# A change to a kernel

A Trainium2 kernel in raw Bass. Each change is traced through the code before it is run; then its result is given, and at the end why.

## The inputs

From the reference program:

~~~python
kernel_name = 'mk_decoder_preln_d1_seqx_r4_25f238'
~~~

The reference program's inputs, by name, type and shape:

~~~text
x: float32 [16, 128, 512]
ctx_2048: float32 [16, 128, 512]
mask_BxS2_bk0: bool [16, 128]
L0_attn_Wq: float32 [512, 512]
L0_attn_bq: float32 [512]
L0_attn_Wk: float32 [512, 512]
L0_attn_bk: float32 [512]
L0_attn_Wv: float32 [512, 512]
L0_attn_bv: float32 [512]
L0_attn_Wo: float32 [512, 512]
L0_attn_bo: float32 [512]
L0_attn_alibi_slopes: float32 [16]
L0_ffn_gate_w: float32 [512, 1536]
L0_ffn_up_w: float32 [512, 1536]
L0_ffn_down_w: float32 [1536, 512]
L0_ffn_gate_scale: float32 [1536]
L0_ffn_up_scale: float32 [1536]
L0_ffn_down_scale: float32 [512]
~~~

## The kernel

This version passes the check below. Parts that the changes do not touch are left out, as marked.

~~~python
from contextlib import ExitStack
import concourse.bass as bass
from concourse import mybir
B, S, D, H, F = 16, 128, 512, 16, 1536
HD = D // H
P = 128
KT = D // P
GT = 4
G = B // GT
TG = GT * S
HG = H // 4
FT = F // P
# ... lines 13 to 31 left out
Q_BANK, K_BANK, S_BANK, C_BANK, E_BANK = 0, 1, 2, 6, 7
PT_BANK, XS_BANK, T2_BANK, RO_BANK = 2, 3, 4, 5
F_BANK = 5
# ... lines 35 to 43 left out
FIRST, REST, ALL = slice(0, P), slice(P, D), slice(0, D)
W_PARTS = ((0, FIRST), (1, FIRST), (0, REST), (1, REST), (2, ALL), (3, ALL))
V_PART, WO_PART = 4, 5
def slabs_at(table, g, hg):
    first = sum(map(sum, table[:g])) + sum(table[g][:hg])
# ... lines 49 to 56 stand in the diff
        def sem(name):
            return ctx.enter_context(nc.semaphore(name))
        bank = [ctx.enter_context(nc.psum_tensor(f"bank{n}", [P, 512], F32)) for n in range(8)]
        def turned(name, shape, where=ctx):
            with ExitStack() as first:
# ... lines 62 to 64 left out
        xn2, xn2_r = turned("xn2", [P, GT, D])
        identity = sb("identity", [P, P], F32R)
        bn = [sb(f"bn{n}", [P, GT, 6], F32) for n in range(2)]
        mv = [sb(f"mv{n}", [P, GT, 2], F32) for n in range(2)]
        var_eps = [sb(f"var_eps{n}", [P, GT], F32) for n in range(2)]
        rstd = [sb(f"rstd{n}", [P, GT], F32) for n in range(2)]
        minus_half = sb("minus_half", [P, GT], F32)
        shift = sb("shift", [P, GT], F32)
        small_c = sb("small_c", [P, 4 * HG + 2 * FT], F32)
        bq_c, bk_c, bv_c, slope_p = (small_c[:, n * HG:(n + 1) * HG] for n in range(4))
        gate_c, up_c = (small_c[:, 4 * HG + n * FT:4 * HG + (n + 1) * FT] for n in range(2))
# ... lines 76 to 93 left out
        slope_part = sb("slope_part", [P, HG], F32)
        in_left = sb("in_left", [P, HG], F32)
        in_right = sb("in_right", [P, HG], F32)
        slope_hi = sb("slope_hi", [P, HG], F32R)
        place_n = sb("place_n", [P, S], F32)
        R_WO, R_XT, R_CT, R_END = 12288, 16384, 20480, 24576
        with ExitStack() as below:
            sb("below_w16", [P, R_XT + 2048], F32, below)
            w16_first = sb("w16_first", [P, W16_FIRST, 2, KT, P], F16, below)
            x16 = sb("x16", [P, KT, TG], F16, below)
            x16_tok = sb("x16_tok", [P, GT, D], F16, below)
        reduced = sb("reduced", [P, R_END], F32R)
        w_hi = reduced[:, 0:6144].rearrange("p (m k n) -> p m k n", m=3, k=KT)
        w_lo = reduced[:, 6144:12288].rearrange("p (m k n) -> p m k n", m=3, k=KT)
        wo_hi = reduced[:, R_WO:R_WO + 2048].rearrange("p (k n) -> p k n", k=KT)
        wo_lo = reduced[:, R_WO + 2048:R_XT].rearrange("p (k n) -> p k n", k=KT)
        xT_hi = reduced[:, R_XT:R_XT + 2048].rearrange("p (k n) -> p k n", k=KT)
        xT_lo = reduced[:, R_XT + 2048:R_CT].rearrange("p (k n) -> p k n", k=KT)
        cT_hi = reduced[:, R_CT:R_CT + 2048].rearrange("p (k n) -> p k n", k=KT)
# ... lines 113 to 118 stand in the diff
            qT = sb("qT", [P, TG], F32, att)
            kT = sb("kT", [P, TG], F32, att)
            bias_l = sb("bias_l", [P, HG, S], F32R, att)
            bias_r = sb("bias_r", [P, HG, S], F32R, att)
            bo_b = sb("bo_b", [P, D], F32, att)
            v = sb("v", [P, GT, D], F32, att)
            probs = sb("probs", [P, 4, GT, S], F32, att)
            ctxT = sb("ctxT", [P, TG], F32, att)
# ... lines 127 to 129 left out
            x2T = sb("x2T", [P, KT, S], F32, att)
            memT_sb = sb("memT_sb", [P, GT, KT, S], F32, att)
# ... lines 132 to 153 left out
        planes_T = xn2[:].rearrange("p i d -> p (i d)").bitcast(BF16)
# ... lines 155 to 157 left out
        x_first_loaded = [sem(f"x_first_loaded{n}") for n in range(GT)]
        x_group_loaded = [sem(f"x_group_loaded{g}") for g in range(G)]
        raw_loaded = [sem(f"raw_loaded{n}") for n in range(len(W_PARTS))]
        small_loaded, bo_loaded, mask_loaded = sem("small_loaded"), sem("bo_loaded"), sem("mask_loaded")
        first_rstd = sem("first_rstd")
        consts_made, identity_made, sums_to_made = sem("consts_made"), sem("identity_made"), sem("sums_to_made")
        part_made, place_made, bits_made, bits_cast = sem("part_made"), sem("place_made"), sem("bits_made"), sem("bits_cast")
        slope_step, bias_made = sem("slope_step"), sem("bias_made")
        w_first_made, w_hi_made, w_lo_made = sem("w_first_made"), sem("w_hi_made"), sem("w_lo_made")
        fuse_c_made = sem("fuse_c_made")
        bn_done, var_ready, eps_added, rstd_ready, xn_ready = (
            [sem(f"{name}{n}") for n in range(2)]
            for name in ("bn_done", "var_ready", "eps_added", "rstd_ready", "xn_ready"))
# ... lines 171 to 176 stand in the diff
        shift_step, shift_made, bv_step = sem("shift_step"), sem("shift_made"), sem("bv_step")
        memT_loaded = [sem(f"memT_loaded{n}") for n in range(GT)]
        mem_loaded = [sem(f"mem_loaded{n}") for n in range(GT)]
        mask_step, mask_ready = sem("mask_step"), sem("mask_ready")
        xs_ready, xs_exped, xs_weight = sem("xs_ready"), sem("xs_exped"), sem("xs_weight")
        mem_hi_made, mem_lo_made, x_pT_hi_made = sem("mem_hi_made"), sem("mem_lo_made"), sem("x_pT_hi_made")
        q_loaded = [sem(f"q_loaded{n}") for n in range(Q_BUFS)]
        q_stored = [sem(f"q_stored{n}") for n in range(Q_BUFS)]
        q_step, q_prepared, q_sum, q_rounded = sem("q_step"), sem("q_prepared"), sem("q_sum"), sem("q_rounded")
        q_over, q_flag, q_flagged, flag_summed = sem("q_over"), sem("q_flag"), sem("q_flagged"), sem("flag_summed")
        gu_loaded = [sem(f"gu_loaded{n}") for n in range(FT)]
        down_loaded, down_late_loaded, down_c_loaded = sem("down_loaded"), sem("down_late_loaded"), sem("down_c_loaded")
        x3_hi_ready, tanh_ready, f_hi_ready, f_lo_ready = (
            sem("x3_hi_ready"), sem("tanh_ready"), sem("f_hi_ready"), sem("f_lo_ready"))
        w16_made = sem("w16_made")
        x16_tok_made, rest_made, plane_made, last_plane_made = (
            sem("x16_tok_made"), sem("rest_made"), sem("plane_made"), sem("last_plane_made"))
        x16_turned, planes_turned, x3_lo_made = sem("x16_turned"), sem("planes_turned"), sem("x3_lo_made")
        y_ready = sem("y_ready")
        y_stored = [sem(f"y_stored{n}") for n in range(2)]
        seat = {}
        seated = [0] * 8
        def wait_filled(e, item):
            b, n = seat[item]
            e.wait_ge(filled[b], n + 1)
            return bank[b]
        def wait_drained(e, item):
            b, n = seat[item]
            e.wait_ge(drained[b], n + 1)
# ... lines 206 to 220 left out
        def _(pe):
# ... lines 222 to 227 left out
            def transposes(dst, src):
                for k in range(KT):
                    ins = pe.transpose(dst[:, k * S:(k + 1) * S].bitcast(F32R), src[:, k * P:(k + 1) * P], identity[:])
                return ins
            def products(dst, pairs):
                for n, (stationary, moving) in enumerate(pairs):
                    ins = pe.matmul(dst, stationary, moving, start=(n == 0), stop=(n == len(pairs) - 1))
# ... lines 235 to 245 stand in the diff
                products(dst[:], [p for k in range(KT) for p in (
                    (xT_hi[:, k, t], w_hi[:, 2, k]), (xT_hi[:, k, t], w_lo[:, 2, k]),
                    (xT_lo[:, k, t], w_hi[:, 2, k]))]).then_inc(done, 1)
            def wo_proj(g, i, b):
                pe.wait_ge(ctx_lo, (g + 1) * HG)
                if g == 0:
                    pe.wait_ge(w_lo_made, WO_PART + 1)
                dst, done = take(("WO", g, i), b)
                t = slice(i * S, (i + 1) * S)
                products(dst[:], [p for k in range(KT) for p in (
                    (cT_hi[:, k, t], wo_hi[:, k]), (cT_hi[:, k, t], wo_lo[:, k]),
# ... lines 257 to 271 stand in the diff
                def part(half, m, w, t, start=False, stop=False):
                    (dst, done), cols = half[m], slice(0, 2 * S) if half is first else slice(2 * S, TG)
                    for k in range(KT):
                        ins = pe.matmul(dst[:, cols], w[:, m, k, FIRST], t[:, k, cols], start=start and k == 0,
                                        stop=stop and k == KT - 1)
                    if stop:
                        ins.then_inc(done, 1)
                pe.wait_ge(xT_hi_ready, 2)
                pe.wait_ge(w_first_made, 1)
                part(first, 0, w_hi, xT_hi, start=True)
                turn_x(0, 3, S_BANK + 3)
                pe.wait_ge(w_hi_made, 1)
                part(first, 1, w_hi, xT_hi, start=True)
                for i in range(2):
                    wait_drained(pe, ("N", 0, i))
                for m in range(2):
                    part(first, m, w_hi, xT_lo)
# ... lines 289 to 291 left out
                pe.wait_ge(xT_hi_ready, GT)
# ... lines 293 to 296 left out
                for i in range(2, GT):
                    wait_drained(pe, ("N", 0, i))
                for m in range(2):
                    part(second, m, w_hi, xT_lo, stop=True)
            def scores(g, hg):
                dst = [take(("S", g, hg, j), S_BANK + j) for j in range(4)]
                if g == 0 and hg < 2:
                    pe.wait_ge(bias_made, 2 * HG if hg else 2)
# ... lines 305 to 309 left out
                wait_drained(pe, ("K", g, hg))
                for i in range(GT):
# ... lines 312 to 315 left out
                    for j in range(4):
                        rows = slice(HD * j, HD * (j + 1))
                        ins = pe.matmul(dst[j][0][:, t], kT[rows, t], qT[rows, t], start=False, stop=(i == GT - 1))
                        if i == GT - 1:
                            ins.then_inc(dst[j][1], 1)
            def context(g, hg):
                m = g * HG + hg
                ctx_out, done = take(("C", g, hg), C_BANK)
# ... lines 324 to 327 left out
                for i in range(GT):
                    for j in range(4):
                        rows = slice(HD * j, HD * (j + 1))
                        ins = pe.matmul(sums[rows, 0:S], sums_to[:, i, :], probs[:, j, i, :], start=(i == 0),
                                        stop=(i == GT - 1))
                ins.then_inc(sums_done, 1)
                for i in range(GT):
# ... lines 335 to 337 left out
                    for j in range(4):
                        rows = slice(HD * j, HD * (j + 1))
                        col = hg * P + HD * j
                        ins = pe.matmul(ctx_out[rows, t], v[:, i, col:col + HD], probs[:, j, i, :], start=True, stop=True)
                ins.then_inc(done, 1)
            def cross(g, k, readout=RO_BANK):
                if 0 <= k - 3 < GT:
                    i = k - 3
                    dst, done = take(("RO", g, i), readout)
# ... lines 347 to 350 left out
                if 0 <= k - 2 < GT:
                    i = k - 2
                    dst, done = take(("PT", g, i), PT_BANK)
                    pe.wait_ge(xs_exped, g * GT + i + 1)
                    pe.transpose(dst[:, 0:S].bitcast(F32R), x_sc_r[:, i % 2, :], identity[:]).then_inc(done, 1)
                if 0 <= k - 1 < GT:
                    i = k - 1
                    dst, done = take(("XS", g, i), XS_BANK)
# ... lines 359 to 361 left out
                if k < GT:
                    dst, done = take(("T2", g, k), T2_BANK)
                    pe.wait_ge(xn_ready[1], g * GT + k + 1)
                    transposes(dst, xn2_r[:, k, :]).then_inc(done, 1)
            def gate_up(g, f, banks):
# ... lines 367 to 377 left out
                if g == 0:
                    for w, name in ((0, "G"), (1, "U")):
                        dst, done = take((name, g, f), banks[w])
# ... lines 381 to 384 left out
                for n, high in enumerate((f % 2 == 0, f % 2 == 1)):
                    for w, name in ((0, "G"), (1, "U")):
                        if n == 0:
                            seats.append(take((name, g, f), banks[w]))
                        dst, done = seats[w]
                        for k in range(KT):
                            weight, part = (w16[f][:, w, k], x16) if high else (gu_w[:, PLACES[f], w, k], cT_lo)
                            ins = pe.matmul(dst[:], weight, part[:, k], start=(n + k == 0), stop=(n == 1 and k == KT - 1))
                        if n == 1:
                            ins.then_inc(done, 1)
            def turn_x3(g, i, b):
                dst, done = take(("T3", g, i), b)
                pe.wait_ge(xn_ready[1], lane_two(g) * GT + i + 1)
                transposes(dst, xn2_r[:, i, :]).then_inc(done, 1)
            def down(g, i, b, first=0, last=FT):
                if first == 0:
                    take(("D", g, i), b)
                dst, done = bank[b], filled[b]
                t = slice(i * S, (i + 1) * S)
                for f in range(first, last):
# ... lines 405 to 408 left out
                    for n, part in enumerate((f_hi, f_lo)):
                        ins = pe.matmul(dst[:], part[:, f, t], down_q[:, f], start=(f + n == 0), stop=(f + n == FT))
                if last == FT:
                    ins.then_inc(done, 1)
            def bias_through():
                dst, done = take(("BO",), PT_BANK)
                pe.wait_ge(bv_step, KT)
                pe.matmul(dst[:], ones[:], ctxT[:], start=True, stop=True).then_inc(done, 1)
            def flag_sum():
                dst, done = take(("F",), F_BANK)
                pe.wait_ge(flag_summed, 1)
                pe.matmul(dst[:, 0:1], ones[:], flag[:], start=True, stop=True).then_inc(done, 1)
# ... lines 421 to 429 left out
            for g in range(G):
# ... lines 431 to 434 left out
                qk_proj("K", g, 1)
                if g >= 2:
                    cross(g - 2, 3)
                for i in range(GT):
                    v_proj(g, i, (C_BANK, E_BANK, Q_BANK, K_BANK)[i])
                    if g == 0 and i == 2:
                        bias_through()
                    if g >= 2 and i != 2:
                        cross(g - 2, (4, 5, None, 6)[i], RO_BANK if i < 3 else Q_BANK)
# ... lines 444 to 446 left out
                qk_proj("K", g, 2)
                if g:
                    for i in range(GT):
                        wo_proj(g - 1, i, (C_BANK, E_BANK, Q_BANK, K_BANK)[i])
                context(g, 1)
# ... lines 452 to 460 stand in the diff
                if g < G - 1:
                    qk_proj("Q", g + 1, 0)
                    if g:
                        cross(g - 1, 0)
                    qk_proj("K", g + 1, 0)
# ... lines 466 to 501 left out
        def _(sp):
            x_t = x.rearrange("b s d -> s b d")
            def weights(n):
                m, cols = W_PARTS[n]
                sp.dma_start(raw[m].rearrange("p (k n) -> p k n", k=KT)[:, :, cols],
                             wT[m].rearrange("(k p) n -> p k n", p=P)[:, :, cols]).then_inc(raw_loaded[n], 16)
            for i in range(GT):
                sp.dma_start(x_res[:, i, :], x_t[:, i, :]).then_inc(x_first_loaded[i], 16)
            sp.dma_start(small_c[:], small).then_inc(small_loaded, 16)
# ... lines 511 to 515 left out
            sp.dma_start(bo_b[:], bo.partition_broadcast(P)).then_inc(bo_loaded, 16)
            weights(WO_PART)
            sp.dma_start(mask_u8[:].rearrange("p b s -> p (b s)"), mask.partition_broadcast(P)).then_inc(mask_loaded, 16)
            def load_slab(n):
# ... lines 520 to 522 left out
                if n >= Q_BUFS:
                    sp.wait_ge(*stored(n - Q_BUFS))
                    sp.wait_ge(q_over, n - Q_BUFS + 1)
                if n < GU_SLABS:
                    src = (gate_w, up_w)[n % 2].rearrange("(k p) (f m) -> f p k m", p=P, m=P)[n // 2]
                    sp.dma_start(dst.rearrange("p (k m) -> p k m", k=KT), src).then_inc(q_loaded[n % Q_BUFS], 16)
                else:
                    src = down_w.rearrange("(f p) n -> f p n", p=P)[n - GU_SLABS]
                    sp.dma_start(dst, src).then_inc(q_loaded[n % Q_BUFS], 16)
# ... lines 532 to 537 stand in the diff
                else:
                    sp.wait_ge(w_lo_made, WO_PART + 1)
                sp.dma_start(memT_sb[:, i], memT[g * GT + i].rearrange("(k p) m -> p k m", p=P)).then_inc(memT_loaded[i], 16)
            def load_mem(g, i):
                if g:
                    wait_filled(sp, ("RO", g - 1, i))
                sp.dma_start(mem_sb[:, i, :], mem[g * GT + i]).then_inc(mem_loaded[i], 16)
            def load_gate_up(f):
                for n in (2 * f, 2 * f + 1):
                    sp.wait_ge(*stored(n))
                sp.dma_start(gu_w[:, PLACES[f]].rearrange("p w k n -> p w (k n)").bitcast(F32),
# ... lines 549 to 551 left out
            for m in range(G - 1):
                sp.wait_ge(w_lo_made, m + 3)
                sp.dma_start(x_res[:, GT * (m + 1):GT * (m + 2), :], x_t[:, GT * (m + 1):GT * (m + 2), :])\
                    .then_inc(x_group_loaded[m + 1], 16)
            def slab_steps(slabs):
# ... lines 557 to 565 stand in the diff
                        wait_filled(sp, ("V", g, GT - 1))
                        for f in range(4):
                            load_gate_up(f)
                    if hg == (0 if g == G - 1 else 1) and g:
                        for i in range(GT):
# ... lines 571 to 573 left out
                    if g == G - 1 and hg == 3:
                        wait_filled(sp, ("K", g, HG - 1))
                        for f in range(4, FT):
                            load_gate_up(f)
                    slab_steps(slabs)
            slab_steps(slabs_after(ROUNDED))
# ... lines 580 to 583 left out
            for n in range(SLABS - Q_BUFS, SLABS):
                sp.wait_ge(*stored(n))
            wait_filled(sp, ("WO", G - 1, GT - 1))
            sp.dma_start(down_q[:, 0:DOWN_FIRST].bitcast(F32),
                         quantized[GU_SLABS:GU_SLABS + DOWN_FIRST].rearrange("f p n -> p f n")).then_inc(down_loaded, 16)
            wait_filled(sp, ("XS", G - 1, GT - 1))
            sp.dma_start(down_c[:], down_s.partition_broadcast(P)).then_inc(down_c_loaded, 16)
            wait_filled(sp, ("U", 0, FT - 1))
            sp.dma_start(down_q[:, DOWN_FIRST:].bitcast(F32),
                         quantized[GU_SLABS + DOWN_FIRST:].rearrange("f p n -> p f n")).then_inc(down_late_loaded, 16)
            def turn_tokens(g):
                sp.wait_ge(last_plane_made, GT * (g - 1))
                sp.dma_start_transpose(out=planes_T.rearrange("p (n s) -> p n s", s=S),
                                       in_=planes(g).rearrange("p i w d -> p (i w d)")).then_inc(planes_turned, 16)
                sp.wait_ge(x16_tok_made, GT * (g - 1))
                wait_filled(sp, ("U", g - 1, FT - 1))
                for i in range(GT):
                    sp.dma_start_transpose(out=x16[:, :, i * S:(i + 1) * S], in_=x16_tok[:, i, :]).then_inc(x16_turned, 16)
            for t in range(B):
                if t in (GT, 2 * GT):
                    turn_tokens(t // GT + 1)
                sp.wait_ge(y_ready, t + 1)
                sp.dma_start(out[t], y_sb[:, t % 2, :]).then_inc(y_stored[t % 2], 16)
            sp.wait_ge(y_stored[0], 16 * B // 2)
            sp.wait_ge(y_stored[1], 16 * B // 2)
        @block.gpsimd
        def _(pool):
# ... lines 611 to 622 left out
            def norm_scale(lane, n):
                added = n + (1 if lane else GT)
                pool.wait_ge(var_ready[lane], n * GT + GT)
# ... lines 626 to 628 left out
                pool.tensor_tensor(rstd[lane][:], var_eps[lane][:], minus_half[:], ALU.pow).then_inc(rstd_ready[lane], 1)
            def low_part(g, hg):
                m = g * HG + hg
                pool.wait_ge(ctx_hi, m + 1)
                pool.tensor_tensor(cT_lo[:, hg, :], ctxT[:], cT_hi[:, hg, :].bitcast(F32), ALU.subtract)\
                    .then_inc(ctx_lo, 1)
            def causal(g, hg, pairs=(0, 2)):
                for j in pairs:
                    pool.wait_ge(exped, (g * HG + hg) * 2 + j // 2 + 1)
# ... lines 638 to 640 left out
            def round_slabs(slabs):
                for n in slabs:
# ... lines 643 to 646 left out
                    pool.tensor_tensor(w, w, m, ALU.subtract).then_inc(q_rounded, 1)
            def flag_slabs(slabs):
                for n in slabs:
                    if n >= GU_SLABS:
                        w = q_w[:, n % Q_BUFS, :]
# ... lines 652 to 659 stand in the diff
            pool.tensor_scalar(even[:], odd[:], -1.0, 1.0, ALU.mult, ALU.add).then_inc(slope_step, 1)
            pool.tensor_scalar(minus_odd[:], odd[:, 0:1], -1.0, 1.0, ALU.mult, ALU.mult).then_inc(slope_step, 1)
            for i in range(GT):
                pool.wait_ge(eps_added[0], i + 1)
                pool.tensor_tensor(rstd[0][:, i:i + 1], var_eps[0][:, i:i + 1], minus_half[:, i:i + 1], ALU.pow)\
                    .then_inc(first_rstd, 1)
                if i == 2:
                    pool.wait_ge(raw_loaded[0], 16)
                    pool.tensor_copy(w_hi[:, 0, :, FIRST], raw[0].rearrange("p (k n) -> p k n", k=KT)[:, :, FIRST])\
                        .then_inc(w_first_made, 1)
                if i < 2:
                    pool.wait_ge(first_rstd, i + 1)
                    pool.tensor_scalar(shift[:, i:i + 1], mv[0][:, i, 0:1], rstd[0][:, i:i + 1], -1.0, ALU.mult, ALU.mult)\
                        .then_inc(shift_made, 1)
            pool.wait_ge(small_loaded, 16)
            pool.tensor_scalar(slope_hi[:], slope_p[:], 1.0, 1.0, ALU.mult, ALU.mult).then_inc(slope_step, 1)
            pool.wait_ge(slope_step, 3)
            pool.tensor_tensor(slope_lo[:], slope_p[:], slope_hi[:].bitcast(F32), ALU.subtract).then_inc(slope_step, 1)
# ... lines 678 to 680 left out
            pool.tensor_scalar(slope_lo[:], slope_lo[:], odd[:, 1:2], 1.0, ALU.mult, ALU.mult).then_inc(slope_step, 1)
# ... lines 682 to 684 left out
            pool.tensor_scalar(in_left[:], slope_part[:], odd[:, 0:1], 1.0, ALU.mult, ALU.mult).then_inc(slope_step, 1)
            pool.tensor_scalar(in_right[:], slope_part[:], even[:, 0:1], 1.0, ALU.mult, ALU.mult).then_inc(slope_step, 1)
# ... lines 687 to 734 left out
            def ffn_low(g, f):
                pool.wait_ge(f_hi_ready, g * FT + f + 1)
                pool.tensor_tensor(f_lo[:, f, :], fused[:, f % 2, :], f_hi[:, f, :].bitcast(F32),
                                   ALU.subtract).then_inc(f_lo_ready, 1)
# ... lines 739 to 760 left out
        def _(act):
            def weight_high(n):
                m, cols = W_PARTS[n]
                act.wait_ge(raw_loaded[n], 16)
                dst = w_hi[:, m] if m < 3 else wo_hi
                act.activation(dst[:, :, cols], raw[m].rearrange("p (k n) -> p k n", k=KT)[:, :, cols],
                               ACT.Copy).then_inc(w_hi_made, 1)
            def x_high(g, i):
                src = wait_filled(act, ("N", g, i))
                act.activation(xT_hi[:, :, i * S:(i + 1) * S], src[:].rearrange("p (k s) -> p k s", k=KT),
                               ACT.Copy).then_inc(xT_hi_ready, 1)
            def k_out(g, hg):
                src = wait_filled(act, ("K", g, hg))
                act.activation(kT[:], src[:], ACT.Identity, bias=bk_c[:, hg:hg + 1]).then_inc(drain_sem(("K", g, hg)), 1)
            def q_out(g, hg):
                src = wait_filled(act, ("Q", g, hg))
                act.activation(qT[:], src[:], ACT.Identity, bias=bq_c[:, hg:hg + 1]).then_inc(drain_sem(("Q", g, hg)), 1)
# ... lines 778 to 785 stand in the diff
            def tanh(g, hg, j):
                src = wait_filled(act, ("S", g, hg, j))
                act.activation(probs[:, j].rearrange("p i s -> p (i s)"), src[:], ACT.Tanh,
                               scale=1.0 / (float(HD) ** 0.5 * CAP)).then_inc(drain_sem(("S", g, hg, j)), 1)
# ... lines 790 to 797 left out
            def context_high(g, hg):
                if g and hg == 0:
                    wait_filled(act, ("WO", g - 1, GT - 1))
                wait_drained(act, ("C", g, hg))
                act.activation(cT_hi[:, hg, :], ctxT[:], ACT.Copy).then_inc(ctx_hi, 1)
            def flag_slabs(slabs):
                for n in slabs:
# ... lines 805 to 808 left out
                    act.activation(over, w, ACT.Copy, scale=OVERFLOWS).then_inc(q_over, 1)
# ... lines 810 to 815 left out
            def cross_first(g, k):
                if 0 <= k - 2 < GT:
# ... lines 818 to 823 left out
                    act.activation(mem_hi[:], mem_sb[:, i, :], ACT.Copy).then_inc(mem_hi_made, 1)
                    src = wait_filled(act, ("PT", g, i))
                    act.activation(x_pT_hi[:, i % 2, :], src[:, 0:S], ACT.Copy).then_inc(x_pT_hi_made, 1)
# ... lines 827 to 836 left out
            def x2_out(g, k):
                src = wait_filled(act, ("T2", g, k))
                act.activation(x2T[:].rearrange("p k s -> p (k s)"), src[:], ACT.Copy)\
                    .then_inc(drain_sem(("T2", g, k)), 1)
            def norm_first(i):
                act.wait_ge(shift_made, i + 1)
                act.activation(xn1[:, i, :], token_tile(0, i), ACT.Identity, bias=shift[:, i:i + 1],
                               scale=rstd[0][:, i:i + 1]).then_inc(xn_ready[0], 1)
# ... lines 845 to 854 left out
            for items in (("Q", "K"), ("Q2", "K2")):
                for name, dst, bias in zip(items, (qT, kT), (bq_c, bk_c)):
                    src, cols = wait_filled(act, (name, 0, 0)), slice(0, 2 * S) if name in "QK" else slice(2 * S, TG)
# ... lines 858 to 860 left out
            for g in range(G):
                flagged = slabs_at(FLAGGED, g, 0)
                if g >= 2:
# ... lines 864 to 868 left out
                    k_out(g, 1)
# ... lines 870 to 873 left out
                else:
# ... lines 875 to 877 left out
                    k_out(g, 1)
                if g:
                    context_high(g - 1, 3)
                else:
                    weight_high(WO_PART)
                for i in range(GT):
                    if i < 3:
                        v_out(g, i)
                        if g >= 2 and i == 0:
# ... lines 887 to 893 stand in the diff
                heads(g, 1, 2)
# ... lines 895 to 914 stand in the diff
                    heads(g, 3, 2)
                    q_out(g + 1, 0)
                    if g:
                        cross(g - 1, 0)
                    k_out(g + 1, 0)
                    if g:
                        cross(g - 1, 1)
                    context_high(g, 2)
                    flag_slabs(slabs_at(FLAGGED, g, 3))
            def x3_high(g):
                for i in range(GT):
                    src = wait_filled(act, ("T3", g, i))
                    act.activation(x16[:, :, i * S:(i + 1) * S], src[:].rearrange("p (k s) -> p k s", k=KT),
                                   ACT.Copy).then_inc(x3_hi_ready, 1)
            def token_high(g, i):
                act.wait_ge(xn_ready[1], lane_two(g) * GT + i + 1)
# ... lines 931 to 934 left out
                act.activation(x16_tok[:, i, :], xn2[:, i, :], ACT.Copy).then_inc(x16_tok_made, 1)
            def token_plane(g, i):
# ... lines 937 to 939 left out
                act.activation(planes(g)[:, i, 0], xn2[:, i, :], ACT.Copy).then_inc(plane_made, 1)
# ... lines 941 to 943 left out
            def high(g, f):
# ... lines 945 to 947 left out
                if g == 0 and f == 2:
                    wait_filled(act, ("C", G - 1, HG - 1))
                if g == 0 and f == 6:
                    act.wait_ge(ctx_lo, G * HG)
# ... lines 952 to 955 left out
                act.activation(f_hi[:, f, :], fused[:, f % 2, :], ACT.Copy).then_inc(f_hi_ready, 1)
# ... lines 957 to 996 left out
        def _(dve):
            def norm_stats(lane, n, i, tile):
                dve.bn_stats(bn[lane][:, i, :], tile).then_inc(bn_done[lane], 1)
            def norm_moments(lane, n):
                for i in range(GT):
                    dve.wait_ge(bn_done[lane], n * GT + i + 1)
                    dve.bn_aggr(mv[lane][:, i, :], bn[lane][:, i, :]).then_inc(var_ready[lane], 1)
            def norm_apply(lane, n, g, tiles=range(GT)):
                dst = (xn1, xn2)[lane]
                if 0 in tiles:
                    dve.wait_ge(rstd_ready[lane], n + lane)
                for i in tiles:
                    dve.tensor_scalar(dst[:, i, :], token_tile(g, i), mv[lane][:, i, 0:1], rstd[lane][:, i:i + 1],
                                      ALU.subtract, ALU.mult).then_inc(xn_ready[lane], 1)
            def x_low(g, i):
                dve.wait_ge(xT_hi_ready, g * GT + i + 1)
                b, _ = seat["N", g, i]
# ... lines 1014 to 1019 stand in the diff
                dve.tensor_tensor(bo_b[:], src[:], bo_b[:], ALU.add).then_inc(drain_sem(("BO",)), 1)
# ... lines 1021 to 1027 stand in the diff
                t = token_tile(g, i)
                dve.wait_ge(bo_added, g * GT + i + 1)
                dve.tensor_tensor(t, src[:], t, ALU.add).then_inc(drain_sem(("WO", g, i)), 1)
                wait_drained(dve, ("WO", g, i))
                norm_stats(1, g, i, t)
            def normalize_context(g, hg):
                m = g * HG + hg
# ... lines 1035 to 1043 left out
                dve.tensor_tensor(ctxT[:], src[:], ctxT[:], ALU.mult).then_inc(drain_sem(("C", g, hg)), 1)
            def masks(g):
# ... lines 1046 to 1051 left out
                dve.tensor_scalar(mask_cap[:], mask_cap[:], UNBOUNDED, -NEG, ALU.mult, ALU.add).then_inc(mask_ready, 1)
            def cross(g, k):
                if 0 <= k - 3 < GT:
# ... lines 1055 to 1060 left out
                    dve.tensor_tensor(x_w[:, n:n + 1], x_rec[:, n:n + 1], valid[:, i:i + 1], ALU.mult).then_inc(xs_weight, 1)
# ... lines 1062 to 1098 left out
            def weight_low(n):
# ... lines 1100 to 1105 left out
                dve.tensor_tensor(lo[:, :, cols], raw[m].rearrange("p (k n) -> p k n", k=KT)[:, :, cols],
                                  hi[:, :, cols].bitcast(F32), ALU.subtract).then_inc(w_lo_made, 1)
# ... lines 1108 to 1112 left out
            for i in range(GT):
# ... lines 1114 to 1116 left out
                dve.bn_aggr(mv[0][:, i, :], bn[0][:, i, :]).then_inc(var_ready[0], 1)
                dve.wait_ge(var_ready[0], i + 1)
                dve.tensor_scalar(var_eps[0][:, i:i + 1], mv[0][:, i, 1:2], EPS, None, ALU.add).then_inc(eps_added[0], 1)
            def norm_late(i):
                dve.wait_ge(first_rstd, i + 1)
                if i == 2:
                    dve.wait_ge(xn_ready[0], 2)
                dve.tensor_scalar(xn1[:, i, :], token_tile(0, i), mv[0][:, i, 0:1], rstd[0][:, i:i + 1],
                                  ALU.subtract, ALU.mult).then_inc(xn_ready[0], 1)
# ... lines 1126 to 1147 left out
            dve.tensor_scalar(half_gate[:], gate_c[:], 0.5, None, ALU.mult).then_inc(fuse_c_made, 1)
            dve.tensor_tensor(fuse_c[:], gate_c[:], up_c[:], ALU.mult).then_inc(fuse_c_made, 1)
            dve.wait_ge(fuse_c_made, 2)
            dve.tensor_scalar(fuse_c[:], fuse_c[:], 0.5, None, ALU.mult).then_inc(fuse_c_made, 1)
            for k in range(KT):
                rows = raw[3][:, k * D:(k + 1) * D]
                if k == 0:
                    dve.wait_ge(raw_loaded[WO_PART], 16)
                    dve.tensor_scalar(ctxT[:], rows, bv_c[:, k:k + 1], None, ALU.mult).then_inc(bv_step, 1)
                else:
                    dve.wait_ge(bv_step, k)
                    dve.scalar_tensor_tensor(ctxT[:], rows, bv_c[:, k:k + 1], ctxT[:], ALU.mult, ALU.add)\
                        .then_inc(bv_step, 1)
            def next_stats(g, tiles=range(GT)):
                if 0 in tiles and g < G:
                    dve.wait_ge(x_group_loaded[g], 16)
# ... lines 1164 to 1169 stand in the diff
                    normalize_context(g - 1, 3)
                if g == 1:
                    prepare_slabs(slabs_at(PREPARED, 0, 3)[1:])
                slabs = slabs_at(PREPARED, g, 0)
                if g >= 2:
# ... lines 1175 to 1182 left out
                else:
                    if g:
                        masks(g - 1)
                    prepare_slabs(slabs[:2])
                    if g == 0:
                        weight_low(WO_PART)
                        bias_out()
# ... lines 1190 to 1204 stand in the diff
                    wo_out(g - 1, 0)
                    prepare_slabs(slabs[1:2])
                    wo_out(g - 1, 1)
                    wo_out(g - 1, 2)
# ... lines 1209 to 1216 left out
                prepare_slabs(slabs_at(PREPARED, g, 2))
                if g == G - 1:
                    src = wait_filled(dve, ("F",))
                    dve.tensor_tensor(fuse_c[:], fuse_c[:], src[:, 0:1].to_broadcast([P, FT]), ALU.add)\
# ... lines 1221 to 1227 stand in the diff
                slabs = slabs_at(PREPARED, g, 3)
                if 0 < g < G - 1:
                    next_stats(g + 2, range(2))
                    cross(g - 1, 1)
# ... lines 1232 to 1239 left out
            def x3_low(g):
                for i in range(GT):
                    b, _ = seat["T3", g, i]
                    dve.wait_ge(x3_hi_ready, (g - 1) * GT + i + 1)
                    dve.tensor_tensor(cT_lo[:, :, i * S:(i + 1) * S], bank[b][:].rearrange("p (k s) -> p k s", k=KT),
                                      x16[:, :, i * S:(i + 1) * S], ALU.subtract)\
                        .then_inc(drain_sem(("T3", g, i)), 1)
            def token_rest(g, i):
                dve.wait_ge(x16_tok_made, GT * (g - 2) + i + 1)
                dve.tensor_tensor(xn2[:, i, :], xn2[:, i, :], x16_tok[:, i, :], ALU.subtract).then_inc(rest_made, 1)
# ... lines 1250 to 1259 left out
            def fuse(g, f):
# ... lines 1261 to 1264 left out
                    .then_inc(drain_sem(("G", g, f)), 1)
# ... lines 1266 to 1269 left out
                dve.scalar_tensor_tensor(fused[:, f % 2, :], ups[:], fuse_c[:, f:f + 1], silu2[:, f % 2, :],
                                         ALU.mult, ALU.mult).then_inc(drain_sem(("U", g, f)), 1)
            def y_out(g, tiles=range(GT)):
                for i in tiles:
# ... lines 1274 to 1279 left out
                    dve.tensor_tensor(y_sb[:, t % 2, :], src[:], down_c[:], ALU.mult).then_inc(drain_sem(("D", g, i)), 1)
# ... lines 1281 to 1287 left out
            for f in range(2, FT):
# ... lines 1289 to 1309 left out
                if f == 10:
                    wait_filled(dve, ("T2", G - 1, GT - 1))
# ... lines 1312 to 1340 left out
def kernel(**inputs):
    import numpy as np
    import concourse.bacc as bacc
    from concourse.bass_utils import run_bass_kernel_spmd
    a = {k: np.asarray(v) for k, v in inputs.items()}
    def per_partition(vector):
# ... lines 1347 to 1352 stand in the diff
        "wT": np.stack([a["L0_attn_W" + n].T for n in "qkvo"]),
        "small": np.concatenate([
            per_partition(a["L0_attn_bq"]), per_partition(a["L0_attn_bk"]), per_partition(a["L0_attn_bv"]),
            np.repeat(a["L0_attn_alibi_slopes"].reshape(HG, 4).T, HD, axis=0),
            per_partition(a["L0_ffn_gate_scale"]), per_partition(a["L0_ffn_up_scale"])], axis=1),
        "bo": a["L0_attn_bo"],
        "gate_w": a["L0_ffn_gate_w"], "up_w": a["L0_ffn_up_w"], "down_w": a["L0_ffn_down_w"],
        "down_s": a["L0_ffn_down_scale"],
    }
    nc = bacc.Bacc("TRN2", target_bir_lowering=False, num_devices=1, dynamic_dma_scratch_size=1024)
    arrays = {f"in_{k}": np.ascontiguousarray(v) for k, v in arrays.items()}
    args = [nc.dram_tensor(k, v.shape, mybir.dt.from_np(v.dtype), kind="ExternalInput").ap()
            for k, v in arrays.items()]
    out = nc.dram_tensor("out", (B, S, D), F32, kind="ExternalOutput").ap()
    build(nc, *args, out)
    r = run_bass_kernel_spmd(nc, [arrays], core_ids=[0])
    return r.results[0]["out"]
~~~

## The check

Each version is built for the chip and then run in the instruction-level simulator with its race detector on. The run must end, and the outputs must be finite and agree with the reference within bounds. A version can fail by a data race, a semaphore race, a deadlock, NaN or inf, wrong values, a read of memory that it has not written, or a refusal by the build. The simulator fills memory that was never written with NaN and refuses most reads of bytes that still belong to an earlier tile. The race detector takes semaphore waits and drains, with what follows from them, as order. Queue order serves between TensorE's matmuls and transposes, except in the row-tile case below; on another engine it does not order a compute instruction's write after an earlier compute instruction's read, whatever the distance. It also counts as data races, when nothing orders them, two engines on one PSUM bank and 32-partition quadrant, reads included; two matmuls from different row tiles of one tiling mode into one bank and quadrant; and two Pool instructions in which different Q7 cores both read or both write the same 16 partitions, the cores being counted from each operand's start partition. A wait on an engine's compute instruction covers its earlier compute instructions. Most reads of SBUF or PSUM bytes last written under another tensor's name are refused, padding included.

## Change 1, to the kernel above

~~~diff
--- before.py
+++ after.py
@@ -49,8 +49,9 @@
     return range(first, first + table[g][hg])
 def slabs_after(table):
     return range(sum(map(sum, table)), SLABS)
-def build(nc, x, memT, mem, mask, wT, small, bo, gate_w, up_w, down_w, down_s, out):
+def build(nc, x, x_turned, memT, mem, mask, wT, small, bo, gate_w, up_w, down_w, down_s, out):
     quantized = nc.dram_tensor("quantized", [SLABS, P, 512], F32).ap()
+    norm_rows = nc.dram_tensor("norm_rows", [G, 2, TG], F32).ap()
     with ExitStack() as ctx:
         def sb(name, shape, dt, where=ctx):
             return where.enter_context(nc.sbuf_tensor(name, shape, dt))
@@ -113,6 +114,7 @@
         cT_lo = reduced[:, R_CT + 2048:R_END].rearrange("p (k n) -> p k n", k=KT)
         gu_w = reduced[:, 0:12288].rearrange("p (f w k n) -> p f w k n", f=FT, w=2, k=KT)
         down_q = reduced[:, R_WO:R_WO + 6144].rearrange("p (f n) -> p f n", f=FT)
+        spread_norm = xn2[:, 0:2, :]
         att = ExitStack()
         with att:
             xn1, xn1_r = turned("xn1", [P, GT, D], att)
@@ -171,6 +173,9 @@
         filled = [sem(f"filled{n}") for n in range(8)]
         drained = [sem(f"drained{n}") for n in range(8)]
         xT_hi_ready = sem("xT_hi_ready")
+        xt_loaded, rows_stored, rows_loaded = sem("xt_loaded"), sem("rows_stored"), sem("rows_loaded")
+        xt_centered, xt_scaled, xT_lo_ready, xT_read = (
+            sem("xt_centered"), sem("xt_scaled"), sem("xT_lo_ready"), sem("xT_read"))
         exped, masked = sem("exped"), sem("masked")
         spread, ctx_hi, ctx_lo = sem("spread"), sem("ctx_hi"), sem("ctx_lo")
         bo_added = sem("bo_added")
@@ -235,11 +240,11 @@
                 return ins
             def turn_x(g, i, b):
                 dst, done = take(("N", g, i), b)
-                pe.wait_ge(xn_ready[0], g * GT + i + 1)
+                pe.wait_ge(xn_ready[0], (GT if g else 0) + i + 1)
                 transposes(dst, xn1_r[:, i, :]).then_inc(done, 1)
             def v_proj(g, i, b):
-                wait_drained(pe, ("N", g, i))
                 if g == 0:
+                    wait_drained(pe, ("N", g, i))
                     pe.wait_ge(w_lo_made, V_PART + 1)
                 dst, done = take(("V", g, i), b)
                 t = slice(i * S, (i + 1) * S)
@@ -257,15 +262,21 @@
                     (cT_lo[:, k, t], wo_hi[:, k]))]).then_inc(done, 1)
             def qk_proj(name, g, hg):
                 m = "QK".index(name)
-                for i in range(GT):
-                    wait_drained(pe, ("N", g, i))
                 if g == 0:
+                    for i in range(GT):
+                        wait_drained(pe, ("N", g, i))
                     pe.wait_ge(w_lo_made, m + 3)
                 dst, done = take((name, g, hg), (Q_BANK, K_BANK)[m])
                 n = slice(hg * P, (hg + 1) * P)
-                products(dst[:], [p for k in range(KT) for p in (
-                    (w_hi[:, m, k, n], xT_hi[:, k]), (w_hi[:, m, k, n], xT_lo[:, k]),
-                    (w_lo[:, m, k, n], xT_hi[:, k]))]).then_inc(done, 1)
+                for k in range(KT):
+                    if g and hg == 0:
+                        pe.wait_ge(xT_lo_ready, (g - 1) * KT + k + 1)
+                    pe.matmul(dst[:], w_hi[:, m, k, n], xT_hi[:, k], start=(k == 0), stop=False)
+                    pe.matmul(dst[:], w_hi[:, m, k, n], xT_lo[:, k], start=False, stop=False)
+                    ins = pe.matmul(dst[:], w_lo[:, m, k, n], xT_hi[:, k], start=False, stop=(k == KT - 1))
+                    if name == "K" and hg == HG - 1 and k < KT - 1:
+                        ins.then_inc(xT_read, 1)
+                ins.then_inc(done, 1)
             def first_qk():
                 first = [take((name, 0, 0), b) for name, b in (("Q", Q_BANK), ("K", K_BANK))]
                 second = [take((name, 0, 0), b) for name, b in (("Q2", C_BANK), ("K2", E_BANK))]
@@ -452,9 +463,9 @@
                 scores(g, 2)
                 qk_proj("Q", g, 3)
                 qk_proj("K", g, 3)
-                for i in range(GT):
-                    turn_x(g + 1, i, (S_BANK, S_BANK + 1, Q_BANK, K_BANK)[i])
                 if g == G - 1:
+                    for i in range(GT):
+                        turn_x(G, i, (S_BANK, S_BANK + 1, Q_BANK, K_BANK)[i])
                     flag_sum()
                 context(g, 2)
                 scores(g, 3)
@@ -532,6 +543,12 @@
             def store_slab(n):
                 wait_rounded(sp, n)
                 sp.dma_start(quantized[n], q_w[:, n % Q_BUFS, :]).then_inc(q_stored[n % Q_BUFS], 16)
+            def load_turned(n):
+                if n == 1:
+                    wait_filled(sp, ("N", 0, GT - 1))
+                else:
+                    sp.wait_ge(xT_lo_ready, KT * (n - 1))
+                sp.dma_start(xn1[:], x_turned[n]).then_inc(xt_loaded, 16)
             def load_memT(g, i):
                 if g:
                     wait_filled(sp, ("XS", g - 1, i))
@@ -557,9 +574,12 @@
                 for n in slabs:
                     store_slab(n)
                     load_slab(n + Q_BUFS)
+            load_turned(1)
             for g in range(G):
                 for hg in range(HG):
                     slabs = slabs_at(ROUNDED, g, hg)
+                    if g < G - 2 and hg == 3:
+                        load_turned(g + 2)
                     if hg == 0 and g == G - 1:
                         slab_steps(slabs[:2])
                         slabs = slabs[2:]
@@ -652,8 +672,10 @@
                         pool.wait_ge(q_flag, n + 1)
                         pool.tensor_tensor(w, w, q_j[:, n % 2, :], ALU.add).then_inc(q_flagged, 1)
             def add_bo(g, i):
-                pool.wait_ge(xn_ready[0], (g + 1) * GT)
-                if g == 0:
+                if g:
+                    pool.wait_ge(var_ready[0], (g + 1) * GT)
+                else:
+                    pool.wait_ge(xn_ready[0], GT)
                     wait_drained(pool, ("BO",))
                 pool.tensor_tensor(token_tile(g, i), token_tile(g, i), bo_b[:], ALU.add).then_inc(bo_added, 1)
             pool.wait_ge(bits_cast, 1)
@@ -778,8 +800,27 @@
             def v_out(g, i):
                 src = wait_filled(act, ("V", g, i))
                 act.activation(v[:, i, :], src[:], ACT.Copy).then_inc(drain_sem(("V", g, i)), 1)
+            def store_rows(g):
+                act.wait_ge(rstd_ready[0], g)
+                row = norm_rows[g].rearrange("w (i s) -> w s i", i=GT)
+                act.dma_start(row[0], mv[0][:, :, 0], allow_slow_non_contiguous=True).then_inc(rows_stored, 16)
+                act.dma_start(row[1], rstd[0][:], allow_slow_non_contiguous=True).then_inc(rows_stored, 16)
+            def load_rows(g):
+                if g >= 3:
+                    wait_filled(act, ("T2", g - 3, GT - 1))
+                act.wait_ge(rows_stored, 32 * g)
+                act.dma_start(spread_norm.rearrange("p w n -> p (w n)"),
+                              norm_rows[g].rearrange("w n -> (w n)").partition_broadcast(P)).then_inc(rows_loaded, 16)
+            def part_high(g, k):
+                act.wait_ge(xt_scaled, (g - 1) * KT + k + 1)
+                if k < KT - 1:
+                    act.wait_ge(xT_read, (g - 1) * (KT - 1) + k + 1)
+                else:
+                    wait_filled(act, ("K", g - 1, HG - 1))
+                act.activation(xT_hi[:, k], xn1[:, k], ACT.Copy).then_inc(xT_hi_ready, 1)
             def norm_apply(g):
-                act.wait_ge(shift_made, 2 + g - 1)
+                act.wait_ge(shift_made, 3)
+                act.wait_ge(xT_lo_ready, KT * (G - 1))
                 for i in range(GT):
                     act.activation(xn1[:, i, :], token_tile(g % G, i), ACT.Identity, bias=shift[:, i:i + 1],
                                    scale=rstd[0][:, i:i + 1]).then_inc(xn_ready[0], 1)
@@ -887,7 +928,11 @@
                             cross_second(g - 2, 4)
                         if g >= 2 and i == 1:
                             cross(g - 2, 5)
+                        if 0 < g < G - 1 and i == 0:
+                            store_rows(g + 1)
                         flag_slabs(flagged[i:i + 1 if i < 2 else None])
+                        if 0 < g < G - 1 and i == 1:
+                            load_rows(g + 1)
                     else:
                         v_out(g, i)
                 heads(g, 1, 0)
@@ -895,20 +940,30 @@
                 q_out(g, 2)
                 k_out(g, 2)
                 if g == 0:
+                    store_rows(1)
                     context_high(g, 0)
-                else:
-                    norm_apply(g + 1)
+                if g == G - 1:
+                    norm_apply(G)
                 flag_slabs(slabs_at(FLAGGED, g, 1))
+                if g == 0:
+                    load_rows(1)
                 if g:
                     context_high(g, 0)
                 heads(g, 2, 0)
                 heads(g, 2, 2)
                 q_out(g, 3)
-                k_out(g, 3)
-                for i in range(GT):
-                    if i == 2:
-                        context_high(g, 1)
-                    x_high(g + 1, i)
+                if g < G - 1:
+                    for k in range(3):
+                        part_high(g + 1, k)
+                    k_out(g, 3)
+                    part_high(g + 1, 3)
+                    context_high(g, 1)
+                else:
+                    k_out(g, 3)
+                    for i in range(GT):
+                        if i == 2:
+                            context_high(g, 1)
+                        x_high(G, i)
                 flag_slabs(slabs_at(FLAGGED, g, 2))
                 if g < G - 1:
                     heads(g, 3, 0)
@@ -1014,6 +1069,17 @@
                 dve.tensor_tensor(xT_lo[:, :, i * S:(i + 1) * S], bank[b][:].rearrange("p (k s) -> p k s", k=KT),
                                   xT_hi[:, :, i * S:(i + 1) * S].bitcast(F32), ALU.subtract)\
                     .then_inc(drain_sem(("N", g, i)), 1)
+            def part_center(g, k):
+                if k == 0:
+                    dve.wait_ge(xt_loaded, 16 * g)
+                    dve.wait_ge(rows_loaded, 16 * g)
+                dve.tensor_tensor(xn1[:, k], xn1[:, k], spread_norm[:, 0], ALU.subtract).then_inc(xt_centered, 1)
+            def part_scale(g, k):
+                dve.wait_ge(xt_centered, (g - 1) * KT + k + 1)
+                dve.tensor_tensor(xn1[:, k], xn1[:, k], spread_norm[:, 1], ALU.mult).then_inc(xt_scaled, 1)
+            def part_low(g, k):
+                dve.wait_ge(xT_hi_ready, g * GT + k + 1)
+                dve.tensor_tensor(xT_lo[:, k], xn1[:, k], xT_hi[:, k].bitcast(F32), ALU.subtract).then_inc(xT_lo_ready, 1)
             def bias_out():
                 src = wait_filled(dve, ("BO",))
                 dve.wait_ge(bo_loaded, 16)
@@ -1021,7 +1087,7 @@
             def norm_shift(g):
                 dve.wait_ge(rstd_ready[0], g)
                 dve.tensor_scalar(shift[:], mv[0][:, :, 0], -1.0, None, ALU.mult).then_inc(shift_step, 1)
-                dve.wait_ge(shift_step, g - 1)
+                dve.wait_ge(shift_step, 1)
                 dve.tensor_tensor(shift[:], shift[:], rstd[0][:], ALU.mult).then_inc(shift_made, 1)
             def wo_out(g, i):
                 src = wait_filled(dve, ("WO", g, i))
@@ -1164,6 +1230,8 @@
                 for i in tiles:
                     norm_stats(0, g, i, token_tile(g % G, i))
                 if GT - 1 in tiles:
+                    if g > 1:
+                        dve.wait_ge(rows_stored, 32 * (g - 1))
                     norm_moments(0, g)
             for g in range(G):
                 if g:
@@ -1190,15 +1258,25 @@
                     prepare_slabs(slabs[2:] if g == 0 else slabs[2:3])
                     if g == 0:
                         next_stats(1)
+                if 0 < g < G - 1:
+                    for k in range(KT):
+                        part_center(g + 1, k)
                 normalize_context(g, 0)
                 if g == 1:
                     prepare_slabs(slabs[3:])
                 slabs = slabs_at(PREPARED, g, 1)
                 if g == 0:
-                    norm_apply(0, 1, 1)
                     prepare_slabs(slabs)
-                else:
-                    norm_shift(g + 1)
+                    for k in range(KT):
+                        part_center(1, k)
+                    for k in range(KT):
+                        part_scale(1, k)
+                else:
+                    if g < G - 1:
+                        for k in range(KT):
+                            part_scale(g + 1, k)
+                    else:
+                        norm_shift(G)
                     if g >= 2:
                         masks(g - 1)
                     prepare_slabs(slabs[:1])
@@ -1221,7 +1299,10 @@
                         .then_inc(drain_sem(("F",)), 1)
                     wait_drained(dve, ("F",))
                 for i in range(GT):
-                    x_low(g + 1, i)
+                    if g < G - 1:
+                        part_low(g + 1, i)
+                    else:
+                        x_low(G, i)
                 if g:
                     norm_apply(1, g - 1, g - 1)
                 normalize_context(g, 2)
@@ -1347,6 +1428,7 @@
         return np.ascontiguousarray(vector.reshape(-1, P).T)
     arrays = {
         "x": a["x"],
+        "x_turned": np.ascontiguousarray(a["x"].reshape(G, GT, S, KT, P).transpose(0, 4, 3, 1, 2)).reshape(G, P, KT, TG),
         "memT": np.ascontiguousarray(a["ctx_2048"].transpose(0, 2, 1)),
         "mem": a["ctx_2048"],
         "mask": np.ascontiguousarray(a["mask_BxS2_bk0"]).reshape(B * S),
~~~

### Trace

Step 1. Hunks in order.
- `build` gains `x_turned`; DRAM `norm_rows` [4, 2, 512] is new.
- `spread_norm = xn2[:, 0:2, :]` borrows two rows of `xn2`.
- Seven semaphores: `xt_loaded`, `rows_stored`, `rows_loaded`, `xt_centered`, `xt_scaled`, `xT_lo_ready`, `xT_read`.
- PE: `turn_x` count; `v_proj` and `qk_proj` wait on N only for g 0; `qk_proj` waits per k and increments `xT_read`; `turn_x` remains only for G.
- SP: `load_turned` writes `xn1`.
- Pool: `add_bo` waits `var_ready[0]` for g>0.
- ACT: `store_rows`, `load_rows`, `part_high`, `norm_apply` once.
- DVE: `part_center`, `part_scale`, `part_low`; `norm_shift` once; `next_stats` waits `rows_stored`.
- Host: `x_turned`.

Step 2. Layout. The host reshapes x to (G, GT, S, KT, P), then transposes to (G, P, KT, GT, S), so partition p of slice k is feature k*128+p and column i*128+s is batch g*4+i, token s. That is the layout of `xT_hi[:, k]`. `norm_rows[g]` read as "w s i" puts mean[s, i] at column i*128+s, the same order. `row[0]` is [128, 4] against `mv[0][:, :, 0]` [128, 4]. Row 1 is rstd, and subtract then multiply gives the norm. Each store has 512 short runs, well under the per-engine descriptor limit. The broadcast fills 1024 contiguous floats per partition. Shapes agree.

Step 3. Who owns `xn1`? `load_turned(1)` waits for N(0,3) filled, the last PE transpose out of `xn1_r`; PE had waited for all four writers. `load_turned(2)` sits at g=0, hg=3 and waits `xT_lo_ready` 4; `load_turned(3)` waits 8. `part_low` waits `xT_hi_ready`, so both the ACT and the DVE reads are over. `xt_loaded` has one DMA in flight at a time: 16, 32, 48 match `16 * g`. `norm_apply(G)` waits `xT_lo_ready` 12 before ACT overwrites `xn1`. Ordered throughout.

Step 4. In-place chain on DVE. `part_scale` waits `xt_centered` (g-1)*4+k+1, after the read and write of centring. `part_high` waits `xt_scaled` likewise. `part_low` waits `xT_hi_ready` g*4+k+1: group 0 gave 4, so group 1 waits 5..8, group 3 waits 13..16, and `x_low(G)` waits 17..20. Through ACT this also carries the completion of `part_scale`. Operands are SBUF at partition 0; the F32R outputs are written by ACT and DVE as F32R. Legal.

Step 5. Can `xT_hi[:, k]` be overwritten while PE reads it? K(g-1,3) increments `xT_read` on its third matmul at k=0,1,2, three per group. `part_high(1,0..2)` waits 1,2,3; `part_high(2, ...)` waits 4,5,6; `part_high(3, ...)` waits 7,8,9. For k=3 it waits K filled. The Q and V products came earlier in PE order, and matmuls complete in order by the Trainium skill's TensorE page. The last increment covers the `xT_lo[:, k]` matmul, so the DVE write is ordered too.

Step 6. PE side. Q(g,0) and K(g,0) wait `xT_lo_ready` (g-1)*4+k+1, which brings the ACT writes with it. Later hg and V follow on PE, so dropping the N waits loses nothing there. The bank is one accumulation group, with start only at k=0 and stop only on the last matmul. For K hg 3 the last instruction carries only `done`.

Step 7. Ordering formerly given by N(g+1). `scores(g,3)` still waits K drained; Q(g+1,0) takes its bank after Q(g,3) drained. DVE's `norm_apply(1, g-1, g-1)` writes `xn2` after PE's T2(g-2,3): now `part_low(g+1,3)` waits ACT, which waited K(g,3) filled, later on PE than `cross(g-2, 3)`. That order survives. ACT's tanh of head group 3 waits S(g,3) filled, which follows `context(g, 2)`.

Step 8. Who owns `xn2[:, 0:2]`? Load 1 precedes every printed use. Load 2, at g=1, follows `part_high(1,3)` on ACT, which waited `xt_scaled` 4. Between loads 2 and 3 DVE writes normalized group 0, and PE reads it up to T2(0,3) at g=2; `load_rows(3)` waits precisely that. DVE overwrites the spread rows in `norm_apply(1, ...)` only after `part_low`, whose ACT wait includes all four `part_scale`. Write and read use the name `xn2`. Whether a left-out line aliases it is not printed.

Step 9. `mv[0]` and `rstd[0]` against the store DMAs. `store_rows(1)` is at g=0, then 2 at g=1 and 3 at g=2; totals are 32, 64, 96. `norm_moments(0, g)` waits 32, 64, 96 for g=2,3,4. Pool rewrites `rstd[0]` only after `var_ready`, hence after that wait. Two DMAs share `rows_stored`, but every wait is for the full total, and the next store needs rstd of the next group, which needs the wait. No partial count can satisfy it. `load_rows(g)` waits 32*g before reading DRAM.

Step 10. `add_bo`. For g=1, `var_ready[0]` 8 means the four `bn_aggr` finished, hence every `bn_stats` read of the token tiles; normalization no longer reads them. For g=0, `xn_ready[0]` 4 sums two ACT and two DVE increments, all required. Then `turn_x(G, i)` waits 5..8, supplied by `norm_apply(G)`. `shift_made` is 2 from Pool plus 1 from `norm_shift`, so 3; `shift_step` is 1.

Step 11. Cycles. At g=0 DVE centres only after ACT `load_rows(1)`. ACT first needs C(0,0) drained, which DVE did before, and the flags of (0,1), whose slabs DVE prepares before centring. At g=1, centring precedes `normalize_context(1, 0)`; ACT issues `load_rows(2)` after V 1, and printed V work needs only earlier banks. `part_high(g+1, 0..2)` before `k_out(g, 3)` needs K(g,3) under way, whose bank was freed by an earlier K drain or WO drain. No circle there.

Step 12. One point stays open: `store_rows(g+1)` waits `rstd_ready[0]` in the V loop, earlier than the former DVE wait. The Pool order of `norm_scale` is in left-out lines 687 to 734. The statistics for group 2 must precede g=1's old `norm_shift(2)`; if Pool scaled only after causal(1,1), ACT would stall. Slab tables are left out too. Printed lines show no such order.

Step 13. Weighing. No printed access is unordered, and the counts agree on the first, middle and last groups. The riskiest new access is the broadcast into `xn2[:, 0:2]` for group 3, closed by `wait_filled(act, ("T2", g - 3, GT - 1))`. The remaining doubt is a stall through the unseen Pool order. The forecast is that the version passes.

Verdict before the run: it passes the check (chance of passing: 77 in 100).

### Result

The version passed the check.

## Why change 1 passed

A near version deadlocked:

~~~text
DeadlockException: Deadlock detected!
simulate(): machine quiescent with 15 timeline(s) still parked — deadlock:
  Core 0: DVE waits for SP, SP waits for ACT, ACT waits for DVE.
  Core 0: DVE is stuck at I-5781 (TensorTensor, kernel.py:1074): rows_loaded (Sem160) is 0 and must be >= 16. SP I-3840 (DMACopy, kernel.py:560) would add 16, but comes 3 instructions after I-3835, where SP is stuck; 2 more instructions would add to
~~~

From that version to this one (the hunks that bear on the fault; one other is left out):

~~~diff
--- before.py
+++ after.py
@@ -550,14 +550,4 @@
                     sp.wait_ge(xT_lo_ready, KT * (n - 1))
                 sp.dma_start(xn1[:], x_turned[n]).then_inc(xt_loaded, 16)
-            def spread_rows(n):
-                sp.wait_ge(rstd_ready[0], n)
-                row = norm_rows[n].rearrange("w (i s) -> w s i", i=GT)
-                sp.dma_start(row[0], mv[0][:, :, 0], allow_slow_non_contiguous=True).then_inc(rows_stored, 16)
-                sp.dma_start(row[1], rstd[0][:], allow_slow_non_contiguous=True).then_inc(rows_stored, 16)
-                if n >= 3:
-                    wait_filled(sp, ("T2", n - 3, GT - 1))
-                sp.wait_ge(rows_stored, 32 * n)
-                sp.dma_start(spread_norm.rearrange("p w n -> p (w n)"), norm_rows[n].rearrange("w n -> (w n)").partition_broadcast(P))\
-                    .then_inc(rows_loaded, 16)
             def load_memT(g, i):
                 if g:
@@ -589,10 +579,4 @@
                 for hg in range(HG):
                     slabs = slabs_at(ROUNDED, g, hg)
-                    if g == 0 and hg == 1:
-                        spread_rows(1)
-                    if 0 < g < G - 1 and hg == 0:
-                        slab_steps(slabs[:g])
-                        slabs = slabs[g:]
-                        spread_rows(g + 1)
                     if g < G - 2 and hg == 3:
                         load_turned(g + 2)
@@ -817,4 +801,15 @@
                 src = wait_filled(act, ("V", g, i))
                 act.activation(v[:, i, :], src[:], ACT.Copy).then_inc(drain_sem(("V", g, i)), 1)
+            def store_rows(g):
+                act.wait_ge(rstd_ready[0], g)
+                row = norm_rows[g].rearrange("w (i s) -> w s i", i=GT)
+                act.dma_start(row[0], mv[0][:, :, 0], allow_slow_non_contiguous=True).then_inc(rows_stored, 16)
+                act.dma_start(row[1], rstd[0][:], allow_slow_non_contiguous=True).then_inc(rows_stored, 16)
+            def load_rows(g):
+                if g >= 3:
+                    wait_filled(act, ("T2", g - 3, GT - 1))
+                act.wait_ge(rows_stored, 32 * g)
+                act.dma_start(spread_norm.rearrange("p w n -> p (w n)"),
+                              norm_rows[g].rearrange("w n -> (w n)").partition_broadcast(P)).then_inc(rows_loaded, 16)
             def part_high(g, k):
                 act.wait_ge(xt_scaled, (g - 1) * KT + k + 1)
@@ -942,8 +941,11 @@
                 k_out(g, 2)
                 if g == 0:
+                    store_rows(1)
                     context_high(g, 0)
                 if g == G - 1:
                     norm_apply(G)
                 flag_slabs(slabs_at(FLAGGED, g, 1))
+                if g == 0:
+                    load_rows(1)
                 if g:
                     context_high(g, 0)
~~~

The new risk is the queue that carries the row broadcast. DVE must see it before `part_center(1, k)`, by `dve.wait_ge(rows_loaded, 16 * g)`. In the near version SP issued it in `spread_rows(1)`, at `if g == 0 and hg == 1`, behind SP's slab work. The message shows DVE wanting `rows_loaded` >= 16. The DMA that gives it, SP I-3840, sits behind I-3835, where SP waits for ACT, and ACT waits for DVE.

What ACT owes SP is likely `q_over`, which `load_slab` awaits with `sp.wait_ge(q_over, n - Q_BUFS + 1)` and ACT's `flag_slabs` increments. The message does not name that semaphore, nor ACT's wait on DVE.

The passing version issues the two stores and the broadcast from ACT: `store_rows(1)` after `k_out(g, 2)`, and `load_rows(1)` after the flags of (0, 1). At g == 0, what ACT needs from DVE at the printed places before `load_rows(1)` stands ahead of centring, among it `normalize_context(0, 0)`, `next_stats(1)` and the `prepare_slabs` calls for the slabs that ACT flags, as far as the slab tables, which are left out, allow it to be read. For g == 1 and 2 centring stands before `normalize_context(g, 0)`, and ACT issues `load_rows(g + 1)` in its V loop, before `context_high(g, 0)`. So SP's slab queue no longer stands between DVE and its rows.

The deciding rule comes from the message and the code: an instruction behind a blocked wait on its own queue cannot be issued. The data order is also kept: `act.wait_ge(rows_stored, 32 * g)` stands before the broadcast reads DRAM, and `dve.wait_ge(rows_stored, 32 * (g - 1))` before `mv[0]` is rewritten.

On a chip. No chip run of this version is shown, and a pass in the simulator leaves that open.

The trace in hindsight. The forecast was right. Step 11 decided it: `load_rows(1)` needs only DVE work placed ahead of centring. It did not weigh SP's slab queue, which the near version shows to be the dangerous one.

Step 1 is false in "`turn_x` remains only for G": `first_qk` keeps `turn_x(0, 3, S_BANK + 3)` for group 0. The verdict does not depend on it.

Step 12 left open the Pool order of `norm_scale` in left-out lines; the pass shows no stall there. Step 8's doubt about an alias of `xn2` in left-out lines led to no refusal or race. The two ACT and two DVE increments in step 10 rest partly on left-out calls.

To carry over. When a DMA that another engine awaits is put on a queue, list the waits already ahead of it there and follow each back to the engine awaiting the DMA; place it on a queue where those waits are met by work ahead of that engine's own wait.
